# A change to a kernel

A Trainium2 kernel in raw Bass. Each change is traced through the code before it is run; then its result is given, and at the end why.

## The inputs

From the reference program:

~~~python
kernel_name = 'mk_adj_resnorm_d1_adj_512_05374a'
_drawn_inputs = setup_inputs
def setup_inputs(seed: int = 0):
    np.random.seed(seed)
    _w = jnp.asarray
    def _rec_inputs():
        import jax
        import jax.numpy as jnp
        _gk = jax.random.key(seed)
        x = -0.0002928 + 1 * jax.random.normal(jax.random.fold_in(_gk, 1), (8, 2048, 512), jnp.float32)
        _w = (1.0 + jnp.arange(2048, dtype=jnp.float32)) ** -0.5
        _w = _w / _w.mean()
        _pij = jnp.clip(0.0078125 * _w[:, None] * _w[None, :], 0.0, 1.0)
        _a = jax.random.uniform(jax.random.fold_in(_gk, 2), (8, 2048, 2048)) < _pij
        adj = _a.astype(jnp.int32)
        return x, adj
    x, adj = _rec_inputs()
    def _L0_gnn_setup():
        import jax, jax.numpy as jnp
        import numpy as np
        NEG_INF = -9000000000000000.0
        ALPHA = 0.2
        key = jax.random.key(seed)
        k1, k2, k3, k4, k5 = jax.random.split(key, 5)
        B, N, F_in, F_out, H = (4, 2048, 512, 64, 8)
        x = jax.random.normal(k1, (B, N, F_in), dtype=jnp.float32)
        adj = jax.random.randint(k2, (B, N, N), 0, 2, dtype=jnp.int32)
        W = jax.random.normal(k3, (H, F_in, F_out), dtype=jnp.float32) * (1.0 / np.sqrt(F_in))
        a1 = jax.random.normal(k4, (H, F_out), dtype=jnp.float32) * (1.0 / np.sqrt(2 * F_out))
        a2 = jax.random.normal(k5, (H, F_out), dtype=jnp.float32) * (1.0 / np.sqrt(2 * F_out))
        return {'x': x, 'adj': adj, 'W': W, 'a1': a1, 'a2': a2}
    _L0_gnn_all = _L0_gnn_setup()
    _L0_gnn_in = {k: v for k, v in _L0_gnn_all.items() if k in ('W', 'a1', 'a2', )}
    del _L0_gnn_all
    return {
        "x": x,
        "adj": adj,
        "L0_gnn_W": _L0_gnn_in["W"],
        "L0_gnn_a1": _L0_gnn_in["a1"],
        "L0_gnn_a2": _L0_gnn_in["a2"],
    }
def setup_inputs(seed=0):
    import zlib
    import numpy as np
    out = dict(_drawn_inputs(seed))
    spreads = {}
    factors = {}
    for name, (base, spread) in spreads.items():
        noise = np.random.default_rng([zlib.crc32(name.encode()), seed]).standard_normal(out[name].shape)
        drawn = base * np.exp(spread * noise) if base else spread * noise
        out[name] = jnp.asarray(drawn.astype(out[name].dtype))
    for name, factor in factors.items():
        out[name] = (out[name] * factor).astype(out[name].dtype)
    return out
~~~

## The kernel

This version passes the check below. Parts that the changes do not touch are left out, as marked.

~~~python
from contextlib import ExitStack
import concourse.bass as bass
from concourse import mybir
P = 128
ALU = mybir.AluOpType
ACT = mybir.ActivationFunctionType
AX = mybir.AxisListType
F32 = mybir.dt.float32
F16 = mybir.dt.float16
BF16 = mybir.dt.bfloat16
FP8 = mybir.dt.float8e4
FP8_WIDE = mybir.dt.float8e5
# ... lines 13 to 21 left out
BLK = 512
QUADS = 2
# ... lines 24 to 27 left out
def cuts_of(k, h):
    if k == 0:
        return CUTS_EARLY.get(h, ()), CUTS_LATE.get(h, ())
    return CUTS[h], ()
def gat_kernel(nc, x, adj, W, a1, a2, out):
    B, N, F = x.shape
    H, _, O = W.shape
    O1 = O + 1
    FC = F // P
    JC = N // P
    IT = BLK // P
    KB = N // BLK
    JQ = JC // QUADS
    JH = JC // 2
    assert F == H * O == 512 and KB % 2 == 0 and H == 2 * IT == 8 and JC == IT * KB and FC == 4
    PIECES = 2 * IT
    UNITS = KB * H
    NBLK = B * KB
    TILE_UNIT = [3 * i // 2 for i in range(JC)]
    LOAD_UNIT = [max(v - 1, 0) for v in TILE_UNIT]
# ... lines 48 to 59 stand in the diff
    S1_ROWS = PARTS * KB * H
    x_tiles = x.rearrange("b (c p e) f -> (b c) e p f", p=P, e=2)
    adj_tiles = adj.rearrange("b (c p e) j -> (b c) e p j", p=P, e=2)
    x_blocks = x.rearrange("b (k c p e) f -> (b k) p c (e f)", k=KB, p=P, e=2)
    out_blocks = out.rearrange("b (k c p e) f -> (b k) p c (e f)", k=KB, p=P, e=2)
    s1_rows = nc.dram_tensor("s1_rows", [(NBLK + KB) * H, BLK], F32, kind="Internal").ap()
    with ExitStack() as ctx:
        def sb(name, shape, dt):
            return ctx.enter_context(nc.sbuf_tensor(name, shape, dt))
        start = {}
        def sem(name, free=None):
            s = ctx.enter_context(nc.semaphore(name))
            start[s] = 0 if free is None else free + 1
            return s
        def at(signal, count):
            return count + start[signal]
        ps = ctx.enter_context(nc.psum_tensor("ps", [P, 8, 512], F32))
        BANK_S1 = 4
        BANK_X = 6
        BANK_MEAN = 6
        BANK_SUM = 7
        BANK_PARTS = 7
        b_both = sb("b_both", [P, JC, H, 2, O1], F16)
        b_hi, b_lo = b_both[:, :, :, 0, :], b_both[:, :, :, 1, :]
# ... lines 84 to 90 stand in the diff
        adj_cut8 = [sb(f"adj_cut8_{i}", [P, JH * P], FP8) for i in range(2)]
        xT = sb("xT", [P, FC, N], F32)
        x_in = [sb(f"x_in{i}", [P, F], F32) for i in range(2)]
        W_sb = sb("W_sb", [P, FC, H * O], F32)
        wa = sb("wa", [P, FC, 32], F32)
        y = [sb(f"y{i}", [P, IT, F], F32) for i in range(2)]
        sT = sb("sT", [P, BLK], F32)
        s1_rest = sb("s1_rest", [P, IT, KB, H], F32)
        s1_parts = sb("s1_parts", [P, IT, PARTS, KB, H], BF16)
        s1_T = sb("s1_T", [S1_ROWS, BLK], BF16)
        s1_pick = sb("s1_pick", [S1_ROWS, KB * H], BF16)
        ident_bf = sb("ident_bf", [P, P], BF16)
        s_col = sb("s_col", [P, JC, 2 * H], F32)
        s2_steep = sb("s2_steep", [P, JC, H], F32)
        s2_neg = sb("s2_neg", [P, JC, H], F32)
# ... lines 106 to 147 left out
        s1_loaded = [sem(f"s1_loaded{i}") for i in range(2)]
        out_stored = sem("out_stored", free=16)
# ... lines 150 to 157 left out
        adj_cut = sem("adj_cut", free=2)
        piece_turned = [sem(f"piece_turned{i}", free=0) for i in range(2)]
        x_turned = sem("x_turned", free=2)
        xT_copied = sem("xT_copied", free=2)
        x_maxed = sem("x_maxed", free=2)
# ... lines 163 to 180 left out
        lo_made = sem("lo_made", free=1)
        x_added = sem("x_added", free=2)
        x_sum_turned = sem("x_sum_turned")
        x_sum_cleared = sem("x_sum_cleared")
        x_sum_spread = sem("x_sum_spread")
        h_mean_summed = sem("h_mean_summed")
        mean_step = sem("mean_step")
        mean_next_made = sem("mean_next_made")
        mean_made = sem("mean_made")
        r_row_made = sem("r_row_made")
        s1_cut = sem("s1_cut")
        s1_turned = sem("s1_turned")
        s1_T_copied = sem("s1_T_copied")
        s1_spread = sem("s1_spread")
        pick_step = sem("pick_step")
# ... lines 196 to 206 stand in the diff
        att_made = sem("att_made", free=1)
        y_made = sem("y_made")
        ln_stats_made = sem("ln_stats_made")
        ln_mv_made = sem("ln_mv_made")
        ln_var_made = sem("ln_var_made")
        ln_rstd_made = sem("ln_rstd_made")
        y_normed = sem("y_normed")
        waited = {e.engine: sem(f"waited_{n}") for n, e in (("sp", nc.sync), ("pe", nc.tensor), ("act", nc.scalar),
                                                            ("dve", nc.vector), ("pool", nc.gpsimd))}
        def words(ap):
            return ap.bitcast(U32)
        def pairs(ap):
            return ap.bitcast(BF16)
        S = 2 * O1
        def slot(bank, it):
            return ps[:, bank + it // 2, it % 2 * S:(it % 2 + 1) * S]
        def slots(bank):
            return ps[:, bank:bank + 2, 0:2 * S].rearrange("p k (t l c) -> p k t c l", t=2, l=2)
        def first_x(i):
            if i % FIRST < 2:
                return x_in[i % FIRST][:]
            return m_neg[0][:].rearrange("p c i -> p (c i)").bitcast(F32)[:, (i % FIRST - 2) * F:(i % FIRST - 1) * F]
        def chunk(tile, j, i0, n):
            return tile[:, j // 2, 2 * i0 + j % 2:2 * (i0 + n):2]
        block = ctx.enter_context(nc.Block())
        @block.sync
        def _(sp):
            def load_s1(u, slot):
                sp.wait_ge(step_dve, at(step_dve, u - 1))
                sp.dma_start(s1_bc[slot][:], s1_rows[bass.ds(u, 1), :].rearrange("a n -> (a n)").partition_broadcast(P)
                             ).then_inc(s1_loaded[slot], 16)
            def load_piece(q, slot, pair, odd):
                sp.wait_ge(adj_cut, at(adj_cut, q - 1))
                sp.dma_start(adj_in[slot][:],
                             adj_tiles[bass.ds(pair, 1), odd, :, slot * JH * P:(slot + 1) * JH * P].rearrange("a p j -> (a p) j")
                             ).then_inc(adj_loaded[slot], 16)
            def turn_piece(q, slot, buf, it):
                sp.wait_ge(adj_cut, at(adj_cut, q + 1))
                sp.sem_inc(waited[sp.engine], 1)
                sp.dma_start_transpose(pairs(maskT[buf][:, slot * JH // 2:(slot + 1) * JH // 2, 2 * it * P:2 * (it + 1) * P]),
                                       pairs(adj_cut8[slot][:])).then_inc(piece_turned[slot], 16)
            def load_x(xi, slot, pair):
                sp.wait_ge(x_turned, at(x_turned, xi - 1))
                sp.wait_ge(x_maxed, at(x_maxed, xi - 1))
                sp.dma_start(x_in[slot][:], x_tiles[bass.ds(pair, 1), slot].rearrange("a p f -> (a p) f")
                             ).then_inc(x_loaded[slot], 16)
            def store_s1(n):
                sp.wait_ge(sT_copied, n + 1)
                for k in range(KB):
                    sp.dma_start(s1_rows[bass.ds((n * KB + k) * H, H), :], sT[32 * k:32 * k + H, :]
                                 ).then_inc(s1_stored, 16)
            def store_block(g, par):
                sp.wait_ge(y_normed, g + 1)
                sp.dma_start(out_blocks[bass.ds((g + NBLK) % NBLK, 1)].rearrange("a p c f -> (a p) c f"),
                             y[par][:].rearrange("p (c e) f -> p c (e f)", e=2)).then_inc(out_stored, 16)
            sp.sem_inc(out_stored, start[out_stored])
            for slot in range(2):
                sp.sem_inc(piece_turned[slot], start[piece_turned[slot]])
            for i in range(JC):
                if i >= FIRST:
                    sp.wait_ge(x_turned, at(x_turned, i - FIRST + 1))
                    sp.wait_ge(x_maxed, at(x_maxed, i - FIRST + 1))
                    sp.wait_ge(x_added, at(x_added, i - FIRST + 1))
                sp.dma_start(first_x(i), x_tiles[i // 2, i % 2]).then_inc(first_loaded[i % FIRST], 16)
                if i == 1:
                    for fc in range(FC):
                        sp.dma_start(W_sb[:, fc, :].rearrange("p (h o) -> p h o", h=H),
                                     W[:, fc * P:(fc + 1) * P, :].rearrange("h p o -> p h o")).then_inc(w_loaded, 16)
                    for n, a in enumerate((a1, a2)):
                        sp.dma_start(y[1][:, n, :], a.rearrange("h o -> (h o)").partition_broadcast(P)
                                     ).then_inc(a_loaded, 16)
            for i in range(2):
                load_piece(i, i % 2, i // 4, i // 2 % 2)
            for q in range(PIECES):
# ... lines 281 to 288 stand in the diff
            with nc.Fori(0, B, engines=[sp.engine], hint_back_edge=True) as b:
                for k in range(KB):
                    g = b * KB + k
                    for h in range(H):
                        unit = k * H + h
                        u = g * H + h
# ... lines 295 to 303 stand in the diff
                        for i in cuts_of(k, h)[0] + cuts_of(k, h)[1]:
                            sp.wait_ge(neg_made, at(neg_made, H * g))
                            sp.sem_inc(waited[sp.engine], 1)
                            turn_piece(PIECES * (g + 1) + i, i % 2, (k + 1) % 2, i // 2)
                            load_piece(PIECES * (g + 1) + i + 2, i % 2,
                                       ((g + 1) * (IT // 2) + (i + 2) // 4) % (NBLK * IT // 2), (i + 2) // 2 % 2)
# ... lines 310 to 315 stand in the diff
                            if k:
                                store_block(g - 1, (k - 1) % 2)
            store_block(NBLK - 1, 1)
            sp.wait_ge(out_stored, at(out_stored, 16 * NBLK))
            for slot in range(2):
                sp.wait_ge(adj_loaded[slot], 16 * ((NBLK + 1) * IT + 1))
                sp.wait_ge(piece_turned[slot], at(piece_turned[slot], 16 * (NBLK + 1) * IT))
                sp.wait_ge(x_loaded[slot], 16 * NBLK * IT // 2)
                sp.wait_ge(s1_loaded[slot], 16 * (B * UNITS // 2 + 1))
        @block.tensor
        def _(pe):
            def turn_x(xi, tile, loaded, nth, slot):
                pe.wait_ge(xT_copied, at(xT_copied, xi - 1))
                pe.wait_ge(loaded, 16 * (nth + 1))
                for fc in range(FC):
                    mm = pe.transpose(ps[:, BANK_X + slot, fc * P:(fc + 1) * P],
                                      tile[:, fc * P:(fc + 1) * P], ident[:])
                mm.then_inc(x_turned, 1)
            def turn_x_sum(n):
                if type(n) is int:
                    pe.wait_ge(x_added, at(x_added, JC))
                else:
                    pe.wait_ge(x_summed, 16 * JC * n)
                pe.wait_ge(xT_copied, at(xT_copied, JC * (n + 1)))
                for fc in range(FC):
                    mm = pe.matmul(ps[:, BANK_SUM, fc:fc + 1], x_sum[:, fc * P:(fc + 1) * P], ones[:, 0:1],
                                   start=True, stop=True)
                mm.then_inc(x_sum_turned, 1)
            def sum_scores(n):
                pe.wait_ge(xT_copied, at(xT_copied, JC * (n + 1)))
                for fc in range(FC):
                    for k in range(KB):
                        mm = pe.matmul(ps[32 * k:32 * (k + 1), BANK_X, :], wa[:, fc, :], xT[:, fc, k * BLK:(k + 1) * BLK],
                                       start=(fc == 0), stop=(fc == FC - 1))
                mm.then_inc(sT_summed, 1)
            def turn_s1(n):
                pe.wait_ge(s1_cut, 4 * (n + 1))
                for t in range(IT):
# ... lines 354 to 360 stand in the diff
                pe.wait_ge(sT_copied, n + 1)
                pe.wait_ge(x_sum_spread, n + 1)
                for t in range(IT):
                    mm = pe.transpose(ps[:, BANK_X + 1, t * P:(t + 1) * P], sT[:, t * P:(t + 1) * P], ident[:])
                mm.then_inc(s_turned, 1)
            def mean_h(n):
                pe.wait_ge(x_sum_spread, n + 1)
                for fc in range(FC):
                    mm = pe.matmul(ps[:, BANK_MEAN, :], prod[:, fc * P:(fc + 1) * P], W_sb[:, fc, :],
                                   start=(fc == 0), stop=(fc == FC - 1))
                mm.then_inc(h_mean_summed, 1)
            pe.nop().then_inc(x_turned, start[x_turned])
            pe.nop().then_inc(unit_done, start[unit_done])
            pe.nop().then_inc(pos_summed, start[pos_summed])
            pe.wait_ge(consts_made, 1)
            pe.wait_ge(tiny_bf_made, 1)
            for i in range(JC):
                turn_x(i, first_x(i), first_loaded[i % FIRST], i // FIRST, i % 2)
                if i == JC - 5:
                    pe.wait_ge(w_abs_made, 1)
                    for fc in range(FC):
                        mm = pe.matmul(ps[:, 0, :], ones[:], y[0][:, fc, :], start=(fc == 0), stop=(fc == FC - 1))
                    mm.then_inc(w_abs_summed, 1)
            turn_x_sum(0)
            pe.wait_ge(wa_made, 1)
            sum_scores(0)
            turn_scores(0)
            mean_h(0)
# ... lines 389 to 399 stand in the diff
                        pe.wait_ge(neg_read, at(neg_read, b * UNITS - 1))
                    if jc >= 3:
                        pe.wait_ge(hi_d_made, b * JC + jc - 2)
                    for fc in range(FC):
                        mm = pe.matmul(ps[:, H_BANKS[jc % 3], :], xT[:, fc, jc * P:(jc + 1) * P], W_sb[:, fc, :],
                                       start=(fc == 0), stop=(fc == FC - 1))
                    mm.then_inc(h_summed, 1)
                for k in range(KB):
                    g = b * KB + k
                    for h in range(H):
                        unit = k * H + h
                        u = g * H + h
                        hp = h % 2
                        if unit == 0:
                            pe.wait_ge(mean_made, b + 1)
                            pe.wait_ge(lo_made, at(lo_made, 2 * JC * b + JC - 1))
                            pe.sem_inc(waited[pe.engine], 1)
                        pe.wait_ge(pos_read, at(pos_read, u))
                        pe.sem_inc(waited[pe.engine], 1)
                        for qd in range(QUADS):
                            pe.wait_ge(pos_made, at(pos_made, QUADS * u + qd + 1))
                            pe.sem_inc(waited[pe.engine], 1)
                            if unit == 0 and qd:
                                pe.wait_ge(lo_made, at(lo_made, 2 * JC * (b + 1) - 7))
                                pe.sem_inc(waited[pe.engine], 1)
                            for it in range(IT):
                                acc = slot(0, it)
                                for j in range(qd * JQ, (qd + 1) * JQ):
# ... lines 428 to 434 stand in the diff
                                        pe.matmul(acc[:, 0:O1], tiny_bf[:], mean[:, h, :], start=False, stop=False)
# ... lines 436 to 444 stand in the diff
                            t = TILE_UNIT.index(unit)
                            turn_x(JC * (b + 1) + t, x_in[t % 2][:], x_loaded[t % 2], b * (JC // 2) + t // 2, t % 2)
                        if unit == XSUM_UNIT:
                            turn_x_sum(b + 1)
                        if unit == S_UNIT:
                            sum_scores(b + 1)
                        if unit == STURN_UNIT:
                            turn_scores(b + 1)
                            mean_h(b + 1)
                        pe.wait_ge(neg_made, at(neg_made, u + 1))
                        pe.sem_inc(waited[pe.engine], 1)
# ... lines 456 to 461 stand in the diff
                                pe.matmul(acc, mask, d_hi[:, j, h, :], start=(j == 0), stop=False)
                                mm = pe.matmul(acc, mask, d_lo[:, j, h, :], start=False, stop=(j == JC - 1))
                        mm.then_inc(unit_done, 1)
        @block.scalar
        def _(act):
            def cut_piece(q, slot, nth):
                act.wait_ge(adj_loaded[slot], 16 * (nth + 1))
                act.sem_inc(waited[act.engine], 1)
                act.wait_ge(piece_turned[slot], at(piece_turned[slot], 16 * nth))
                act.sem_inc(waited[act.engine], 1)
                nc.scalar.activation(adj_cut8[slot][:], adj_in[slot][:], ACT.Relu, scale=STEEP, saturate=False
                                     ).then_inc(adj_cut, 1)
            def copy_xT(xi, slot, col):
                act.wait_ge(x_turned, at(x_turned, xi + 1))
                bank = ps[:, BANK_X + slot, :].rearrange("p (c n) -> p c n", c=FC)
                nc.scalar.activation(xT[:, :, col:col + P], bank, ACT.Copy).then_inc(xT_copied, 1)
            def copy_s1(n):
                act.wait_ge(s1_turned, n + 1)
                nc.scalar.activation(s1_T[:], ps[0:S1_ROWS, BANK_PARTS, :], ACT.Copy).then_inc(s1_T_copied, 1)
            def copy_scores(n):
                act.wait_ge(sT_summed, n + 1)
                nc.scalar.activation(sT[:], ps[:, BANK_X, :], ACT.Copy).then_inc(sT_copied, 1)
            def exponentials(n):
                act.wait_ge(s_rel_made, n + 1)
# ... lines 486 to 503 stand in the diff
            act.nop().then_inc(xT_copied, start[xT_copied])
            act.nop().then_inc(step_act, start[step_act])
            for i in range(JC):
                copy_xT(i, i % 2, i * P)
            for i in range(4):
                cut_piece(i, i % 2, i // 2)
            copy_scores(0)
            cut_piece(4, 0, 2)
            copy_s1(0)
            cut_piece(5, 1, 2)
            exponentials(0)
# ... lines 515 to 521 stand in the diff
                    for h in range(H):
                        unit = k * H + h
                        u = g * H + h
                        early, late = cuts_of(k, h)
                        for i in early:
                            cut_piece(PIECES * (g + 1) + i, i % 2, (g + 1) * IT + i // 2)
                        if unit - 2 in TILE_UNIT:
                            t = TILE_UNIT.index(unit - 2)
# ... lines 530 to 545 stand in the diff
        def _(dve):
            V = nc.vector
            def max_x(tile, loaded, nth, col):
                dve.wait_ge(loaded, 16 * (nth + 1))
                V.tensor_reduce(xmax[:, col:col + 1], tile, AX.X, ALU.max,
                                apply_absolute_value=True).then_inc(x_maxed, 1)
            def take_pos(u, h):
                hp = h % 2
                dve.wait_ge(pos_summed, at(pos_summed, u + 1))
                dve.wait_ge(att_made, at(att_made, u - 1))
                dve.sem_inc(waited[dve.engine], 1)
                V.tensor_reduce(total[hp][:], slots(0), AX.X, ALU.add).then_inc(pos_read, 1)
            def take_neg(u, h, it0):
                hp = h % 2
                r = r_row[:, it0:it0 + IT, h:h + 1].to_broadcast([P, IT, O1])
                dve.wait_ge(unit_done, at(unit_done, u + 1))
                neg = ps[:, 2 + hp, 0:IT * O1].rearrange("p (t c) -> p t c", t=IT)
                V.tensor_tensor(neg_part[:], neg, r, ALU.mult).then_inc(neg_read, 1)
                dve.wait_ge(neg_read, at(neg_read, u + 1))
                V.tensor_tensor(total[hp][:], total[hp][:], neg_part[:], ALU.add).then_inc(total_made, 1)
                dve.wait_ge(total_made, u + 1)
                V.reciprocal(den_inv[hp][:], total[hp][:, :, O]).then_inc(den_inverted, 1)
# ... lines 568 to 571 left out
            def ln_statistics(g, par):
                for t in range(IT // 2, IT):
                    ins = V.bn_stats(ln_stats[:, t, :], y[par][:, t, :])
                ins.then_inc(ln_stats_made, 1)
                dve.wait_ge(ln_stats_made, g + 1)
                dve.sem_inc(waited[dve.engine], 1)
                for t in range(IT):
                    ins = V.bn_aggr(ln_mv[:, t, :], ln_stats[:, t, :])
                ins.then_inc(ln_mv_made, 1)
                dve.wait_ge(ln_mv_made, g + 1)
                V.tensor_scalar(ln_var[:], ln_mv[:, :, 1], EPS_LN, None, ALU.add).then_inc(ln_var_made, 1)
            def ln_apply(g, par):
                dve.wait_ge(ln_rstd_made, g + 1)
                for t in range(IT):
                    ins = V.tensor_scalar(y[par][:, t, :], y[par][:, t, :], ln_mv[:, t, 0:1], ln_rstd[:, t:t + 1],
                                          ALU.subtract, ALU.mult)
                ins.then_inc(y_normed, 1)
            def spread_x_sum(n):
                dve.wait_ge(x_sum_turned, n + 1)
                for fc in range(FC):
                    ins = V.tensor_scalar(prod[:, fc * P:(fc + 1) * P], ones[:], ps[:, BANK_SUM, fc:fc + 1], None,
                                          ALU.mult)
                ins.then_inc(x_sum_spread, 1)
            def score_maxima(n):
                dve.wait_ge(s_turned, n + 1)
                V.tensor_copy(s_col[:].rearrange("p (k t) s -> p t k s", t=IT),
                              ps[:, BANK_X + 1, :].rearrange("p (t k s) -> p t k s", t=IT, k=KB)[:, :, :, 0:2 * H]
# ... lines 599 to 628 left out
            def no_edge(n):
                both = slice(0, 2 * LOW)
                dve.wait_ge(h_mean_summed, n + 1)
                V.tensor_scalar(mean_f[both, :, 0:O], ps[both, BANK_MEAN, :].rearrange("p (h o) -> p h o", h=H),
# ... lines 633 to 639 left out
            def turn_s2(n):
                s2 = s_col[:, :, H:2 * H]
                V.tensor_scalar(s2_steep[:], s2, STEEP, None, ALU.mult)
                V.tensor_scalar(s2_neg[:], s2, -1.0, None, ALU.mult).then_inc(s2_turned, 1)
# ... lines 644 to 657 left out
                                       op0=ALU.mult, op1=ALU.subtract)
                dve.wait_ge(r_row_made, b + 1)
                dve.wait_ge(k_made, b + 1)
            def split_chunk(b, jc):
                bank = ps[:, H_BANKS[jc % 3], :].rearrange("p (h o) -> p h o", h=H)
                full_b = prod[:].rearrange("p (h o) -> p h o", h=H)
                full_d = prod_d[:].rearrange("p (h o) -> p h o", h=H)
                kb = k_b[:, jc, :].unsqueeze(2).to_broadcast([P, H, O])
                kd = k_d[:, jc, :].unsqueeze(2).to_broadcast([P, H, O])
                dve.wait_ge(h_summed, b * JC + jc + 1)
                V.tensor_tensor(b_hi[:, jc, :, 0:O], bank, kb, ALU.mult)
                dve.wait_ge(lo_made, at(lo_made, 2 * JC * b + 2 * jc - 1))
                V.tensor_tensor(full_b, bank, kb, ALU.mult).then_inc(hi_b_made, 1)
# ... lines 671 to 712 stand in the diff
            V.nop().then_inc(neg_made, start[neg_made])
            V.nop().then_inc(pos_read, start[pos_read])
            V.nop().then_inc(neg_read, start[neg_read])
            V.memset(tiny_bf[:], TINY).then_inc(tiny_bf_made, 1)
            dve.wait_ge(consts_made, 1)
            V.tensor_copy(ident_bf[:], ident[:]).then_inc(pick_step, 1)
            dve.wait_ge(pick_step, 1)
            V.tensor_tensor(s1_pick[:], ident_bf[0:S1_ROWS, 0:KB * H], ident_bf[0:S1_ROWS, KB * H:2 * KB * H], ALU.add
                            ).then_inc(pick_step, 1)
            dve.wait_ge(pick_step, 2)
            V.tensor_tensor(s1_pick[:], s1_pick[:], ident_bf[0:S1_ROWS, 2 * KB * H:3 * KB * H], ALU.add).then_inc(pick_step, 1)
            V.memset(wa[:], 0.0)
            V.memset(mean_f[:], SPLIT_TOP)
            V.memset(mean_next[:], 0.0).then_inc(setup_step, 1)
            for i in range(JC):
# ... lines 728 to 731 left out
                if 4 <= i < 8:
                    fc = i - 4
                    ins = V.scalar_tensor_tensor(out=y[0][:, fc, :], in0=W_sb[:, fc, :], scalar=-1.0, in1=W_sb[:, fc, :],
                                                 op0=ALU.mult, op1=ALU.max)
                    if fc == FC - 1:
                        ins.then_inc(w_abs_made, 1)
                if i >= 8:
                    n, fc = divmod(i - 8, FC)
# ... lines 740 to 747 left out
            dve.wait_ge(w_abs_summed, 1)
            V.tensor_reduce(w_norm[:], ps[:, 0, :], AX.X, ALU.max).then_inc(setup_step, 1)
            spread_x_sum(0)
            dve.wait_ge(setup_step, 2 + 2 * 2 * FC)
            score_maxima(0)
            cut_s1(0)
            turn_s2(0)
            exponents(0)
            no_edge(0)
            with nc.Fori(0, B, engines=[dve.engine], hint_back_edge=True) as b:
                batch_start(b)
                for jc in range(JC):
# ... lines 760 to 773 stand in the diff
                                work(KB * b - 1, 1)
                for k in range(KB):
                    g = b * KB + k
# ... lines 777 to 795 stand in the diff
                            score_maxima(b + 1)
                            cut_s1(b + 1)
                        if unit == STAT_UNIT + 1:
                            exponents(b + 1)
                        if unit == STAT_UNIT + 2:
                            no_edge(b + 1)
                            turn_s2(b + 1)
                            dve.sem_inc(waited[dve.engine], 1)
                        for when, work in ((1, ln_first_half), (2, ln_statistics), (3, ln_apply)):
# ... lines 805 to 814 stand in the diff
            ln_apply(NBLK - 1, 1)
        @block.gpsimd
        def _(pool):
            G = nc.gpsimd
            def add_first_x(i):
                pool.wait_ge(x_added, at(x_added, i))
                pool.wait_ge(first_loaded[i % FIRST], 16 * (i // FIRST + 1))
                G.tensor_tensor(x_sum[:], x_sum[:], first_x(i), ALU.add).then_inc(x_added, 1)
            def add_x(xi, t, odd, pair):
                if t > 0:
                    pool.wait_ge(x_summed, 16 * xi)
                    pool.sem_inc(waited[pool.engine], 1)
                G.dma_start(x_sum[:], x_tiles[bass.ds(pair, 1), odd].rearrange("a p f -> (a p) f"),
                            accum_op=ALU.add).then_inc(x_summed, 16)
            def clear_x_sum(n):
                pool.wait_ge(x_sum_turned, n + 1)
                pool.sem_inc(waited[pool.engine], 1)
                G.memset(x_sum[:], 0.0).then_inc(x_sum_cleared, 1)
                pool.wait_ge(x_sum_cleared, n + 1)
                pool.sem_inc(waited[pool.engine], 1)
            def spread_maxima(n):
                pool.wait_ge(stat_made, n + 1)
                pool.sem_inc(waited[pool.engine], 1)
# ... lines 838 to 841 left out
            def divide_unit(u, h, g, par):
                hp = h % 2
                pool.wait_ge(den_inverted, u + 1)
                G.tensor_tensor(den_scaled[hp][:], den_inv[hp][:], bound[:].to_broadcast([P, IT]), ALU.mult
# ... lines 846 to 849 left out
                G.tensor_tensor(y[par][:, :, h * O:(h + 1) * O], total[hp][:, :, 0:O],
                                den_scaled[hp][:].unsqueeze(2).to_broadcast([P, IT, O]), ALU.mult).then_inc(att_made, 1)
            def residual(g, par):
                pool.wait_ge(att_made, at(att_made, UNITS // KB * (g + 1)))
                pool.sem_inc(waited[pool.engine], 1)
# ... lines 855 to 873 left out
            with nc.Fori(0, B, engines=[pool.engine], hint_back_edge=True) as b:
                pool.wait_ge(bound_step, 3 * b + 3)
                pool.wait_ge(att_made, at(att_made, UNITS * b))
                pool.sem_inc(waited[pool.engine], 1)
                G.tensor_copy(bound[:], bound_next[:]).then_inc(bound_taken, 1)
                with pool.If(b > 0):
                    residual(KB * b - 1, 1)
                for jc in range(JC):
                    full_b = prod[:].rearrange("p (h o) -> p h o", h=H)
                    full_d = prod_d[:].rearrange("p (h o) -> p h o", h=H)
                    pool.wait_ge(hi_b_made, b * JC + jc + 1)
                    G.tensor_tensor(b_lo[:, jc, :, 0:O], full_b, b_hi[:, jc, :, 0:O], ALU.subtract).then_inc(lo_made, 1)
                    pool.wait_ge(hi_d_made, b * JC + jc + 1)
                    G.tensor_tensor(d_lo[:, jc, :, 0:O], full_d, d_hi[:, jc, :, 0:O], ALU.subtract).then_inc(lo_made, 1)
                    if jc == 12:
                        with pool.If(b > 0):
                            deviation(KB * b - 1)
                pool.wait_ge(bound_taken, b + 1)
                for k in range(KB):
                    g = b * KB + k
                    for h in range(H):
# ... lines 895 to 906 left out
                        if unit == STAT_UNIT:
# ... lines 908 to 929 left out
~~~

## The check

Each version is built for the chip and then run in the instruction-level simulator with its race detector on. The run must end, and the outputs must be finite and agree with the reference within bounds. A version can fail by a data race, a semaphore race, a deadlock, NaN or inf, wrong values, a read of memory that it has not written, or a refusal by the build. The simulator fills memory that was never written with NaN and refuses most reads of bytes that still belong to an earlier tile.

## Change 1, to the kernel above

~~~diff
--- before.py
+++ after.py
@@ -48,12 +48,14 @@
     XSUM_UNIT, S_UNIT, STURN_UNIT, STAT_UNIT = 24, 25, 27, 28
     H_BANKS = (7, 6, 2)
     def dve_slots(unit):
-        k, h = divmod((unit - 2) % UNITS, H)
-        if unit in (0, 1) or k * H + h == STAT_UNIT:
+        k, h = divmod((unit - 3) % UNITS, H)
+        if unit in (0, 1, 2) or k * H + h == STAT_UNIT:
             return DVE_SLOTS[1]
-        if (k and h in (2, 3)) or k * H + h in (0, STAT_UNIT + 1):
+        if k and h in (2, 3):
             return DVE_SLOTS[2]
         return DVE_SLOTS[3]
+    def before(unit):
+        return {0: UNITS - (UNITS - 2), 1: UNITS + 1 - (UNITS - 1), 2: UNITS + 2 - (UNITS - 3)}.get(unit, 3)
     FIRST = 6
     LOW = 32
     PARTS = 3
@@ -84,7 +86,7 @@
         d_hi = sb("d_hi", [P, JC, H, O1], F16)
         d_lo = sb("d_lo", [P, JC, H, O1], F16)
         maskT = [sb(f"maskT{i}", [P, JC // 2, 2 * BLK], FP8) for i in range(2)]
-        m_pos = [sb(f"m_pos{i}", [P, JC // 2, 2 * BLK], FP8) for i in range(2)]
+        m_pos = [sb(f"m_pos{i}", [P, JC // 2, 2 * BLK], FP8) for i in range(3)]
         m_neg = [sb(f"m_neg{i}", [P, JC // 2, 2 * BLK], FP8) for i in range(2)]
         s1_bc = [sb(f"s1_bc{i}", [P, BLK], F32) for i in range(2)]
         adj_in = [sb(f"adj_in{i}", [P, JH * P], I32) for i in range(2)]
@@ -196,11 +198,11 @@
         step_act = sem("step_act", free=QUADS)
         step_dve = sem("step_dve", free=1)
         pos_made = sem("pos_made", free=QUADS)
-        neg_made = sem("neg_made", free=1)
+        neg_made = sem("neg_made", free=3)
         pos_read = sem("pos_read", free=0)
         neg_read = sem("neg_read", free=1)
         unit_done = sem("unit_done", free=1)
-        pos_summed = sem("pos_summed", free=1)
+        pos_summed = sem("pos_summed", free=3)
         total_made = sem("total_made")
         den_inverted = sem("den_inverted")
         den_made = sem("den_made")
@@ -281,8 +283,8 @@
                 if q == 4:
                     store_s1(0)
                     sp.wait_ge(s1_stored, 16 * KB)
-                    load_s1(0, 0)
-                    load_s1(1, 1)
+                    for unit in range(2):
+                        load_s1(unit, unit)
                 turn_piece(q, q % 2, 0, q // 2)
                 i = q + 2
                 load_piece(i, i % 2, i // 4, i // 2 % 2)
@@ -295,9 +297,14 @@
                         if unit == 2:
                             with sp.If(b > 0):
                                 store_block(g - 1, 1)
-                        if unit == UNITS - 2:
+                        if unit == UNITS - 3:
                             sp.wait_ge(s1_stored, 16 * KB * (b + 2))
-                        load_s1(u + 2, h % 2)
+                        if unit == UNITS - 1:
+                            sp.sem_inc(waited[sp.engine], 1)
+                            with sp.If(b < B - 1):
+                                load_s1(u + 3, (h + 1) % 2)
+                        elif unit:
+                            load_s1(u + 3, (h + 1) % 2)
                         for t in range(JC):
                             if LOAD_UNIT[t] == unit == 0:
                                 load_x(JC * (b + 1) + t, t % 2, ((b + 1) * (JC // 2) + t // 2) % (NBLK * IT // 2))
@@ -310,6 +317,10 @@
                         for t in range(JC):
                             if LOAD_UNIT[t] == unit > 0:
                                 load_x(JC * (b + 1) + t, t % 2, ((b + 1) * (JC // 2) + t // 2) % (NBLK * IT // 2))
+                        if unit == 0:
+                            with sp.If(b < 1):
+                                load_s1(2, 0)
+                            load_s1(u + 3, (h + 1) % 2)
                         if unit == STURN_UNIT + 1:
                             store_s1(b + 1)
                         if h == 5:
@@ -354,7 +365,10 @@
                     mm = pe.matmul(ps[0:S1_ROWS, BANK_PARTS, t * P:(t + 1) * P],
                                    s1_parts[:, t, :, :, :].rearrange("p a k h -> p (a k h)"), ident_bf[:], start=True, stop=True)
                 mm.then_inc(s1_turned, 1)
-            def spread_s1(unit):
+            def spread_s1(unit, u):
+                if type(u) is not int:
+                    pe.wait_ge(step_act, at(step_act, QUADS * (u - 1)))
+                    pe.sem_inc(waited[pe.engine], 1)
                 pe.matmul(ps[:, BANK_S1 + unit % 2, :], s1_pick[:, unit:unit + 1].to_broadcast([S1_ROWS, P]), s1_T[:],
                           start=True, stop=True).then_inc(s1_spread, 1)
             def turn_scores(n):
@@ -389,11 +403,13 @@
             turn_s1(0)
             pe.wait_ge(s1_T_copied, 1)
             for unit in range(2):
-                spread_s1(unit)
+                spread_s1(unit, unit)
             with nc.Fori(0, B, engines=[pe.engine], hint_back_edge=True) as b:
                 for jc in range(JC):
                     if jc == 0:
                         pe.wait_ge(s1_T_copied, b + 1)
+                    if jc == 8:
+                        spread_s1(2, b * UNITS + 2)
                     if jc == 1:
                         pe.wait_ge(mean_step, 2 * b + 1)
                     if jc == 2:
@@ -428,7 +444,7 @@
                                     if unit == 0 and it == 0 and j >= JC - 3:
                                         pe.wait_ge(lo_made, at(lo_made, 2 * JC * b + 2 * j + 1))
                                         pe.sem_inc(waited[pe.engine], 1)
-                                    mask = chunk(m_pos[hp], j, it * P, P).bitcast(FP8_WIDE)
+                                    mask = chunk(m_pos[unit % 3], j, it * P, P).bitcast(FP8_WIDE)
                                     mm = pe.matmul(acc, mask, b_both[:, j, h, :, :], start=(j == 0 and it % 2 == 0),
                                                    stop=(j == JC - 1 and it % 2 == 1))
                                     if j == 0:
@@ -436,9 +452,6 @@
                         mm.then_inc(pos_summed, 1)
                         if unit == 0:
                             pe.wait_ge(lo_made, at(lo_made, 2 * JC * (b + 1)))
-                        if unit == UNITS - 2:
-                            pe.wait_ge(s1_T_copied, b + 2)
-                        spread_s1((unit + 2) % UNITS)
                         if unit == STAT_UNIT + 1:
                             turn_s1(b + 1)
                         if unit in TILE_UNIT:
@@ -456,6 +469,12 @@
                         pe.wait_ge(neg_read, at(neg_read, u - 1))
                         pe.sem_inc(waited[pe.engine], 1)
                         for it in range(IT):
+                            if it == IT // 2 and unit < UNITS - 3:
+                                spread_s1(unit + 3, u + 3)
+                            if it == IT // 2 and unit >= UNITS - 2:
+                                if unit == UNITS - 2:
+                                    pe.wait_ge(s1_T_copied, b + 2)
+                                spread_s1(unit + 2 - UNITS, u + 2)
                             acc = ps[:, 2 + hp, it * O1:(it + 1) * O1]
                             for j in range(JC):
                                 mask = chunk(m_neg[hp], j, it * P, P).bitcast(FP8_WIDE)
@@ -486,18 +505,19 @@
                 nc.scalar.activation(e_b[:], s2_rel[:], ACT.Exp)
                 nc.scalar.activation(e_d[:], s2_rel[:], ACT.Exp, scale=SLOPE)
                 nc.scalar.activation(r_next[:], r_in[:], ACT.Exp, scale=SLOPE - 1.0).then_inc(exp_made, 1)
-            def compare(u, h, unit):
+            def compare(u, unit):
+                h = unit % H
                 act.wait_ge(s1_spread, u + 1)
                 act.sem_inc(waited[act.engine], 1)
-                act.wait_ge(neg_made, at(neg_made, u - 1))
+                act.wait_ge(neg_made, at(neg_made, u - before(unit) + 1))
                 act.sem_inc(waited[act.engine], 1)
-                act.wait_ge(pos_summed, at(pos_summed, u - 1))
+                act.wait_ge(pos_summed, at(pos_summed, u - before(unit) + 1))
                 act.sem_inc(waited[act.engine], 1)
                 for qd in range(QUADS):
                     for c in range(JQ):
                         if c not in dve_slots(unit)[qd]:
                             j = qd * JQ + c
-                            ins = nc.scalar.activation(chunk(m_pos[h % 2], j, 0, BLK), ps[:, BANK_S1 + h % 2, :], ACT.Relu,
+                            ins = nc.scalar.activation(chunk(m_pos[unit % 3], j, 0, BLK), ps[:, BANK_S1 + unit % 2, :], ACT.Relu,
                                                        bias=s2_steep[:, j, h:h + 1], scale=STEEP, saturate=False)
                     ins.then_inc(step_act, 1)
             act.nop().then_inc(adj_cut, start[adj_cut])
@@ -515,7 +535,7 @@
             cut_piece(6, 0, 3)
             cut_piece(7, 1, 3)
             act.wait_ge(s2_turned, 1)
-            compare(0, 0, 0)
+            compare(0, 0)
             with nc.Fori(0, B, engines=[act.engine], hint_back_edge=True) as b:
                 for k in range(KB):
                     g = b * KB + k
@@ -530,16 +550,15 @@
                             copy_xT(JC * (b + 1) + t, t % 2, t * P)
                         if unit == STURN_UNIT:
                             copy_scores(b + 1)
-                        if unit == STAT_UNIT + 2:
+                        if unit < UNITS - 1:
+                            compare(u + 1, unit + 1)
+                        else:
                             copy_s1(b + 1)
-                        if unit < UNITS - 1:
-                            compare(u + 1, (h + 1) % H, unit + 1)
-                        else:
                             exponentials(b + 1)
                             with act.If(b < B - 1):
                                 act.wait_ge(s2_turned, b + 2)
                                 act.sem_inc(waited[act.engine], 1)
-                                compare(u + 1, 0, 0)
+                                compare(u + 1, 0)
                         for i in late:
                             cut_piece(PIECES * (g + 1) + i, i % 2, (g + 1) * IT + i // 2)
         @block.vector
@@ -671,42 +690,37 @@
                 V.tensor_tensor(d_hi[:, jc, :, 0:O], bank, kd, ALU.mult)
                 dve.wait_ge(lo_made, at(lo_made, 2 * JC * b + 2 * jc))
                 V.tensor_tensor(full_d, bank, kd, ALU.mult).then_inc(hi_d_made, 1)
-            def compare(u, h, nth, unit):
+            def compare(u, unit, nth):
+                h = unit % H
                 hp = h % 2
-                dve.wait_ge(neg_made, at(neg_made, u - 1))
+                dve.wait_ge(neg_made, at(neg_made, u - before(unit) + 1))
                 dve.sem_inc(waited[dve.engine], 1)
                 dve.wait_ge(s1_loaded[hp], 16 * (nth + 1))
                 dve.sem_inc(waited[dve.engine], 1)
                 for qd, chunks in dve_slots(unit).items():
                     for c in chunks:
                         j = qd * JQ + c
-                        ins = V.tensor_scalar(chunk(m_pos[hp], j, 0, BLK).bitcast(FP8_WIDE), s1_bc[hp][:], s2_neg[:, j, h:h + 1],
+                        ins = V.tensor_scalar(chunk(m_pos[unit % 3], j, 0, BLK).bitcast(FP8_WIDE), s1_bc[hp][:], s2_neg[:, j, h:h + 1],
                                               STEP_UP, ALU.is_gt, ALU.mult, saturate=False)
                 ins.then_inc(step_dve, 1)
-            def make_pos(u, h, mask, qd, first_of_block=None):
-                hp = h % 2
+            def make_pos(u, unit, qd, blk):
+                mask = maskT[unit // H % 2]
                 if qd == 0:
-                    if first_of_block is not None:
+                    if unit % H == 0:
                         for slot in range(2):
-                            dve.wait_ge(piece_turned[slot], at(piece_turned[slot], 16 * IT * (first_of_block + 1)))
+                            dve.wait_ge(piece_turned[slot], at(piece_turned[slot], 16 * IT * (blk + 1)))
                             dve.sem_inc(waited[dve.engine], 1)
                     dve.wait_ge(step_dve, at(step_dve, u + 1))
                 dve.wait_ge(step_act, at(step_act, QUADS * u + qd + 1))
                 js = slice(qd * JQ // 2, (qd + 1) * JQ // 2)
-                V.tensor_tensor(words(m_pos[hp][:, js, :]), words(m_pos[hp][:, js, :]),
+                V.tensor_tensor(words(m_pos[unit % 3][:, js, :]), words(m_pos[unit % 3][:, js, :]),
                                 words(mask[:, js, :]), ALU.bitwise_and).then_inc(pos_made, 1)
-            def make_neg(u, h, mask):
-                hp = h % 2
+            def make_neg(u, unit):
+                mask = maskT[unit // H % 2]
                 dve.wait_ge(unit_done, at(unit_done, u - 1))
                 dve.wait_ge(pos_made, at(pos_made, QUADS * (u + 1)))
-                V.tensor_tensor(words(m_neg[hp][:]), words(m_pos[hp][:]), words(mask[:]), ALU.bitwise_xor
+                V.tensor_tensor(words(m_neg[unit % 2][:]), words(m_pos[unit % 3][:]), words(mask[:]), ALU.bitwise_xor
                                 ).then_inc(neg_made, 1)
-            def make_masks(u, h, mask, first_of_block=None, before=None):
-                for qd in range(QUADS):
-                    make_pos(u, h, mask, qd, first_of_block)
-                if before is not None:
-                    take_pos(u - 1, before)
-                make_neg(u, h, mask)
             V.nop().then_inc(x_maxed, start[x_maxed])
             V.nop().then_inc(step_dve, start[step_dve])
             V.nop().then_inc(pos_made, start[pos_made])
@@ -760,14 +774,16 @@
                     split_chunk(b, jc)
                     if jc == 5:
                         with dve.If(b < 1):
-                            compare(0, 0, 0, 0)
-                            make_masks(0, 0, maskT[0], 0)
+                            compare(0, 0, 0)
+                            for qd in range(QUADS):
+                                make_pos(0, 0, qd, 0)
+                            make_neg(0, 0)
                     if jc == 6:
-                        compare(b * UNITS + 1, 1, b * (UNITS // 2), 1)
+                        compare(b * UNITS + 1, 1, b * (UNITS // 2))
                     if jc in (7, 8):
-                        make_pos(b * UNITS + 1, 1, maskT[0], jc - 7)
+                        make_pos(b * UNITS + 1, 1, jc - 7, 0)
                     if jc == 9:
-                        make_neg(b * UNITS + 1, 1, maskT[0])
+                        compare(b * UNITS + 2, 2, b * (UNITS // 2) + 1)
                     for when, work in ((11, ln_first_half), (12, ln_statistics), (14, ln_apply)):
                         if jc == when:
                             with dve.If(b > 0):
@@ -777,19 +793,12 @@
                     for h in range(H):
                         unit = k * H + h
                         u = g * H + h
-                        if unit == UNITS - 1:
-                            with dve.If(b < B - 1):
-                                make_masks(u + 1, 0, maskT[0], g + 1)
-                            take_pos(u, h)
-                        elif h == H - 1:
-                            make_masks(u + 1, 0, maskT[(k + 1) % 2], g + 1, before=h)
-                        elif unit > 0:
-                            make_masks(u + 1, h + 1, maskT[k % 2], before=h)
-                        else:
-                            take_pos(u, h)
+                        if unit < UNITS - 1:
+                            make_neg(u + 1, unit + 1)
                         if unit in TILE_UNIT:
                             t = TILE_UNIT.index(unit)
                             max_x(x_in[t % 2][:], x_loaded[t % 2], b * (JC // 2) + t // 2, t)
+                        take_pos(u, h)
                         if unit == XSUM_UNIT + 1:
                             spread_x_sum(b + 1)
                         if unit == STAT_UNIT:
@@ -805,10 +814,19 @@
                             if h == when and k:
                                 work(g - 1, (k - 1) % 2)
                         if unit < UNITS - 2:
-                            compare(u + 2, (h + 2) % H, g * (H // 2) + (h + 2) // 2, unit + 2)
-                        elif unit == UNITS - 2:
+                            for qd in range(QUADS):
+                                make_pos(u + 2, unit + 2, qd, g + 1)
+                        if unit < UNITS - 3:
+                            compare(u + 3, unit + 3, g * (H // 2) + (h + 3) // 2)
+                        if unit == UNITS - 2:
                             with dve.If(b < B - 1):
-                                compare(u + 2, 0, (g + 1) * (H // 2), 0)
+                                compare(u + 2, 0, (g + 1) * (H // 2))
+                        if unit == UNITS - 1:
+                            dve.sem_inc(waited[dve.engine], 1)
+                            with dve.If(b < B - 1):
+                                for qd in range(QUADS):
+                                    make_pos(u + 1, 0, qd, g + 1)
+                                make_neg(u + 1, 0)
                         take_neg(u, h, k * IT)
             ln_first_half(NBLK - 1, 1)
             ln_statistics(NBLK - 1, 1)
~~~

### Trace

1. The hunks in order.
- `dve_slots` shifts by 3; `before(unit)` is new.
- `m_pos` goes from 2 to 3 buffers (+8192 bytes per partition).
- `neg_made` and `pos_summed` get `free=3`, so they start at 4.
- SP: `s1_bc` is loaded three units ahead, with two `If`s, and the `s1_stored` wait moves to unit 29.
- PE: `spread_s1` (banks 4/5) waits `step_act` and moves into the negative loop and to `jc == 8`; the mask index is `unit % 3`.
- ACT: `compare` has new waits; `copy_s1` moves to unit 31.
- DVE: `compare`, `make_pos` and `make_neg` are reindexed; the main loop is reordered.

2. Constants: JC=16, KB=4, H=8, UNITS=32, B=8, QUADS=2. Is `before` right at the batch wrap?
- Unit 0 uses buffer 0; the last earlier user is unit 30 (30%3=0), distance 2.
- Unit 1 uses buffer 1; the last is unit 31, distance 2.
- Unit 2 uses buffer 2; the last is unit 29, distance 5.
- Others have distance 3.

The dictionary gives 2, 2, 5 and default 3. The smallest first-batch wait is u=2: 2-5+1+4 = 2, and the start value 4 meets it.

3. Can ACT overwrite `m_pos` under a reader? Its `compare(u)` waits `at(neg_made, u - before(unit) + 1)` and the same for `pos_summed`. This covers both the PE positive reads and the DVE xor of the old unit. The increments sit on the last matmul and on the xor. The Trainium skill's page on TensorE says that matmuls complete in program order, so the last one speaks for the group. Closed.

4. DVE `compare` does not wait `pos_summed`. Could it write while PE reads? `compare(u+3)` comes after `take_pos(u, h)`, whose `dve.wait_ge(pos_summed, at(pos_summed, u + 1))` covers unit u, the old user. At unit 30, `compare(u + 2, 0, ...)` needs unit 30, just taken. Units 1 and 2 run at jc 6 and 9, after units 31 and 29 were taken. Closed.

5. Same-engine order on DVE. `make_pos` reads what `compare` wrote: `step_dve` at u+1 is waited. `make_neg` reads after `pos_made` at 2(u+1). `compare(u+3)` overwrites what `make_neg(u)` read: `neg_made` at u+1. Each counter must also rise in unit order:
- `step_dve`: 31 at unit 28, 0 at unit 30, 1 at jc 6, 2 at jc 9, 3 at unit 0.
- `pos_made`: 31 at unit 29, 0 at unit 31, 1 at jc 7-8, 2 at unit 0.
- `neg_made`: 31 at unit 30, 0 at unit 31, 1 at unit 0.

All are monotone.

6. Banks 4/5. `spread_s1` for u waits `at(step_act, QUADS * (u - 1))`, which means compares 0..u-2. The bank's last reader is u-2.
- Middle: PE unit 10 spreads 13 after compare 11.
- Wrap: unit 30 spreads the next 0 after compare 30; unit 31 spreads 1 after 31; jc 8 spreads 2 after the new 0.

Units 0..28 spread 3..31 and unit 29 spreads nothing, so `s1_spread` counts in order. The spread falls inside the negative loop, but that accumulates in bank 2+hp. The skill's PSUM page says that a starting matmul clears the written bits of its own bank, so the sum survives.

7. `s1_T` and bank 7. `copy_s1` overwrites `s1_T` after `s1_turned`, raised by PE at unit 29, after the last old spread at unit 28. PE waits `s1_T_copied` at b+2 before spreading the new 0. Bank 7 is next written by H chunk 0, behind `s1_T_copied, b + 1`. Closed.

8. `s1_bc`. `load_s1(u)` waits compares 0..u-2, so the slot is free. `(h+1)%2` is the parity of u+3. Units 0 and 1 are loaded first; unit 2 in unit 0 only for b=0, otherwise at unit 31. Unit 29 loads the next unit 0, behind `s1_stored`. In the last batch units 29 and 30 load 256 and 257 and unit 31 loads nothing: 258 loads, 129 per slot, equal to the final wait 16*(128+1). Row 257 is below 288. DVE's `nth` equals u//2 in every call.

9. Deadlock, ordinary unit u. `make_pos(u+2)` before `take_neg(u)` needs ACT compare u+2. That needs neg and pos of u-1 and spread u+2, issued by PE in unit u-1 after compare u. PE unit u needs compare u+1 for its own spread; that needs only u-2. No cycle.

10. Block edge: `make_pos` for the new block now waits `piece_turned` at h=6 instead of h=7. Could a cut at h=7, in the left-out table, be stuck? SP at h=7 needs DVE compare u6+2, done in DVE unit u6-1. ACT at h=7 needs neg and pos of u6-1 and the spread from PE u6-1. Neither needs DVE to leave unit u6. Closed for any cut position.

11. Batch edge. PE unit 30 stops for `s1_T_copied`; ACT unit 31 gives it after its cuts, which may need SP unit 31. SP unit 31 needs DVE `compare(0)`, at DVE unit 30 before `take_neg(30)`. `compare(0)` needs the row from SP unit 29. No loop. At the start of b=0, SP's load 2 waits compare 0 (jc 5), and load 3 waits compare 1 (jc 6). PE jc 8 waits ACT compare 0, made before the loop.

12. `turn_s2(b + 1)` at DVE unit 30 rewrites `s2_steep`. Does ACT's compare 31 still read it? DVE passed `make_pos(31)` at unit 29 with the full `step_act` count. Closed. `turn_s2` followed by `compare(0)` keeps its former adjacency.

13. `maskT` reuse: SP waits `neg_made` at 8g, after the last xor of the old block. The start shift is applied by `at`.

14. Space. Printed tensors:
- `b_both` 33280, `d_hi`+`d_lo` 33280, `maskT` 16384, `m_pos` 24576, `m_neg` 16384, `s1_bc` 4096, `adj_in` 8192, `adj_cut8` 2048, `xT` 32768;
- `x_in` 4096, `W_sb` 8192, `wa` 512, `y` 16384, `sT` 2048, the rest 4672.

The sum is 206912 bytes. Lines 106 to 147, with `prod`, `x_sum`, `total`, `mean_f` and more, are left out. The printed uses suggest well over 14 KiB there, which would put even the passing version above the skill's approximate 208 KiB. The exact limit and total cannot be formed, so some risk of a refused build remains.

15. No printed line yields a race or cycle. The riskiest new access is the compare into the third buffer across the wrap, closed by `before` with `neg_made`/`pos_summed`. A pass is the forecast, with SBUF space as the main doubt.

Verdict before the run: it passes the check (chance of passing: 76 in 100).

### Result

The version passed the check.

## Why change 1 passed

A near version deadlocked:

~~~text
DeadlockException: Deadlock detected!
simulate(): machine quiescent with 5 timeline(s) still parked — deadlock:
  The program has branches, so an instruction said to be still to come may never run.
  Core 0: SP is stuck at I-12633 (FusedRegOps, just before kernel.py:238): step_dve (Sem164) is 258 and must be >= 259. Everything found on this core that adds to it has run; DVE I-11775 (TensorScalarPtr, kernel.py:699) is the last in program order.
  Core 0: PE is stuck at I-12532 (EventSemaphore): barrier_Pool_Activation_PE_DVE_SP_release (Sem97) is 0 and must be >= 1. PL I-12539 (EventSemaphore) would add 4, but comes 1 instruction after I-12538, where PL is stuck.
[cut]
~~~

From that version to this one:

~~~diff
--- before.py
+++ after.py
@@ -300,5 +300,9 @@
                         if unit == UNITS - 3:
                             sp.wait_ge(s1_stored, 16 * KB * (b + 2))
-                        if unit:
+                        if unit == UNITS - 1:
+                            sp.sem_inc(waited[sp.engine], 1)
+                            with sp.If(b < B - 1):
+                                load_s1(u + 3, (h + 1) % 2)
+                        elif unit:
                             load_s1(u + 3, (h + 1) % 2)
                         for t in range(JC):
@@ -329,5 +333,5 @@
                 sp.wait_ge(piece_turned[slot], at(piece_turned[slot], 16 * (NBLK + 1) * IT))
                 sp.wait_ge(x_loaded[slot], 16 * NBLK * IT // 2)
-                sp.wait_ge(s1_loaded[slot], 16 * (B * UNITS // 2 + 2 - slot))
+                sp.wait_ge(s1_loaded[slot], 16 * (B * UNITS // 2 + 1))
         @block.tensor
         def _(pe):
~~~

It holds because every look-ahead load on SP has a compare left to free its slot. `load_s1(u)` waits `at(step_dve, u - 1)`, which means compares 0 to u-2 have finished. `step_dve` starts at 2 (`free=1`). With B=8 and UNITS=32, the DVE makes 256 compares, so it ends at 258.

In the last batch, unit 29 loads 256 and waits for 255+2=257. Unit 30 loads 257 and waits for 258. Both are met. Unit 31 (u=255) would load 258 and wait for 257+2=259, which no compare can supply. `with sp.If(b < B - 1):` skips that load.

The near version ran it under a bare `if unit:`. Its message fits exactly: SP stuck with `step_dve` 258, "must be >= 259", and everything that adds to it already run. The other parked engine shown, PE, waits at a barrier.

The final count changes with the guard: loads 0 to 257 make 129 per slot, and `16 * (B * UNITS // 2 + 1)` is 16*129. The old `2 - slot` asked slot 0 for a 130th load.

The deciding rule comes from the code's own counts, confirmed by the message: a wait may not ask for more increments than the program makes.

The third `m_pos` buffer is kept safe by the waits with `before(unit)`, with distances 2, 2, 5 and otherwise 3, and against PE's reads on the DVE side by `take_pos`, which precedes the compare.

On a chip. No chip run of this version is shown, and a pass in the simulator leaves that open.

The trace in hindsight. The forecast was right. Step 8 decided it: "unit 31 loads nothing", 258 loads, 129 per slot, final wait 16*129. It did not work out the 259 against 258 that makes the guard necessary, but its counts agree.

Step 12 closed the `turn_s2` to `compare(0)` adjacency on the former code. The diff supports it: in DVE unit 30 the compare of the next unit 0 still follows `turn_s2(b + 1)` with only the `sem_inc` and the `If` between them. The `neg_made` wait in that compare guards `m_pos`, not `s2_neg`.

Step 14 rested on left-out lines. Its printed sum, 206912 bytes, recounts. The pass settles that the build accepts the space; the exact total stays unprinted. Step 10 covered the left-out cut table by an argument for any position, and the run met no deadlock there.

To carry over. When a load is issued further ahead in a loop, compare the wait of the last trips' look-ahead loads with the semaphore's final value, start value included. Then recount the loads that the closing wait expects.
